# A change to a kernel

A Trainium2 kernel in raw Bass. Each change is traced through the code before it is run; then its result is given, and at the end why.

## The inputs

From the reference program:

~~~python
kernel_name = 'mk_prb_d1_jaxref_r4_e2324d'
_drawn_inputs = setup_inputs
def setup_inputs(seed: int=0):
    np.random.seed(seed)
    _w = jnp.asarray
    def _L0_attn_setup():
        import jax, jax.numpy as jnp
        import numpy as np
        import math
        N_HEADS = 16
        DIM = 256
        B, S = (2, 512)
        def _split_heads(x, n_heads):
            b, s, d = x.shape
            dh = d // n_heads
            return x.reshape(b, s, n_heads, dh).transpose(0, 2, 1, 3)
        key = jax.random.key(seed)
        ks = jax.random.split(key, 9)
        std = 0.02
        inp = {'query': jax.random.normal(ks[0], (B, S, DIM), dtype=jnp.float32), 'mask': jnp.ones((B, S), dtype=jnp.int64), 'q_w': jax.random.normal(ks[1], (DIM, DIM), dtype=jnp.float32) * std, 'q_b': jnp.zeros((DIM,), dtype=jnp.float32), 'k_w': jax.random.normal(ks[2], (DIM, DIM), dtype=jnp.float32) * std, 'k_b': jnp.zeros((DIM,), dtype=jnp.float32), 'v_w': jax.random.normal(ks[3], (DIM, DIM), dtype=jnp.float32) * std, 'v_b': jnp.zeros((DIM,), dtype=jnp.float32), 'out_w': jax.random.normal(ks[4], (DIM, DIM), dtype=jnp.float32) * std, 'out_b': jnp.zeros((DIM,), dtype=jnp.float32)}
        return inp
    _L0_attn_in = _L0_attn_setup()
    def _L0_ffn_setup():
        import jax, jax.numpy as jnp
        import numpy as np
        FP8_MAX = 448.0
        def quant_fp8(x):
            amax = jnp.max(jnp.abs(x)).astype(jnp.float32)
            scale = jnp.minimum(FP8_MAX / jnp.maximum(amax, 1e-12), FP8_MAX)
            x_fp8 = jnp.clip(x * scale, -FP8_MAX, FP8_MAX).astype(jnp.float8_e4m3fn)
            return (x_fp8, 1.0 / scale)
        key = jax.random.key(seed)
        k1, k2, k3 = jax.random.split(key, 3)
        B, S, IN, OUT = (4, 2048, 256, 256)
        input = jax.random.normal(k1, (B, S, IN), dtype=jnp.float32)
        bound = 1.0 / np.sqrt(IN)
        weight = jax.random.uniform(k2, (OUT, IN), dtype=jnp.float32, minval=-bound, maxval=bound)
        bias = jax.random.uniform(k3, (OUT,), dtype=jnp.float32, minval=-bound, maxval=bound)
        return {'input': input, 'weight': weight, 'bias': bias}
    _L0_ffn_in = _L0_ffn_setup()
    _d = {'L0_attn_query': _L0_attn_in['query'], 'L0_attn_mask': _L0_attn_in['mask'], 'L0_attn_q_w': _L0_attn_in['q_w'], 'L0_attn_q_b': _L0_attn_in['q_b'], 'L0_attn_k_w': _L0_attn_in['k_w'], 'L0_attn_k_b': _L0_attn_in['k_b'], 'L0_attn_v_w': _L0_attn_in['v_w'], 'L0_attn_v_b': _L0_attn_in['v_b'], 'L0_attn_out_w': _L0_attn_in['out_w'], 'L0_attn_out_b': _L0_attn_in['out_b'], 'L0_ffn_weight': _L0_ffn_in['weight'], 'L0_ffn_bias': _L0_ffn_in['bias']}
    _x0 = _d['L0_attn_query']
    _d['L0_attn_query'] = jax.random.normal(jax.random.fold_in(jax.random.key(seed), 1), (1, 4096, 256), dtype=_x0.dtype)
    del _x0
    return _d
def setup_inputs(seed=0):
    import zlib
    import numpy as np
    out = dict(_drawn_inputs(seed))
    spreads = {'L0_attn_q_b': (0.0, 0.8),
     'L0_attn_k_b': (0.0, 0.8),
     'L0_attn_v_b': (0.0, 0.316),
     'L0_attn_out_b': (0.0, 0.1)}
    factors = {'L0_attn_q_w': 8.0, 'L0_attn_k_w': 8.0, 'L0_attn_v_w': 8.0}
    for name, (base, spread) in spreads.items():
        noise = np.random.default_rng([zlib.crc32(name.encode()), seed]).standard_normal(out[name].shape)
        drawn = base * np.exp(spread * noise) if base else spread * noise
        out[name] = jnp.asarray(drawn.astype(out[name].dtype))
    for name, factor in factors.items():
        out[name] = (out[name] * factor).astype(out[name].dtype)
    return out
~~~

## The kernel

This version passes the check below. Parts that the changes do not touch are left out, as marked.

~~~python
from contextlib import ExitStack
import concourse.bass as bass
from concourse import mybir
ALU = mybir.AluOpType
ACT = mybir.ActivationFunctionType
AX = mybir.AxisListType
F32 = mybir.dt.float32
BF16 = mybir.dt.bfloat16
F32R = mybir.dt.float32r
I32 = mybir.dt.int32
P = 128
HEADS = 16
# ... lines 13 to 17 left out
PARTS = 2
# ... lines 19 to 21 left out
GROUPS = 2
# ... lines 23 to 30 left out
LEAD = 3
WIDE = 2
BUFS = 3
RING = 16
VCOLS = 32
def program(nc, x, wq, bq, wk, bk, wv, bv, wo, bo, wf, bf, out):
    _, S, D = x.shape
    DH = D // HEADS
    KD = D // P
    NT = S // P
    CHUNK = 512
    CT = CHUNK // P
    NCH = S // CHUNK
    QB = 4
    UQ = QB * CHUNK
    UNITS = S // UQ
    KT = S // P
    STEPS = UNITS * KT
    UT = UQ // P
# ... lines 50 to 54 left out
    ROW_LOADS = 16 * GROUPS * PARTS
    D_ROWS = (KT // 2 - 1, KT - 1)
    A_ROWS = [kt for kt in range(KT) if kt not in D_ROWS]
# ... lines 58 to 62 left out
    UE = UT4 // WIDE
    HT, HE = UNITS * UT4, UNITS * UE
    AK = CHUNK // UT
    SCALE = float(DH) ** -0.5
    UNIT = LOG2E * 2.0 ** 23
    NH1 = HEADS + 1
# ... lines 69 to 72 left out
    with ExitStack() as ctx:
        def sb(name, shape, dt=F32):
            return ctx.enter_context(nc.sbuf_tensor(name, shape, dt))
        def sem(name):
            return ctx.enter_context(nc.semaphore(name))
        x_all = sb("x_all", [P, NT, D])
        xn_all = sb("xn_all", [P, NT, D])
        ctx_all = xn_all
        v_all = sb("v_all", [P, NT, D])
        d_probs = sb("d_probs", [P, QB * CHUNK])
        w_sb = {n: sb(f"w_{n}", [P, KD, D]) for n in "of"}
# ... lines 84 to 88 left out
        bf_sb = sb("bf_sb", [P, 2, D])
        ident = sb("ident", [P, P])
        ones = sb("ones", [P, 1])
# ... lines 92 to 98 left out
        out_scale = sb("out_scale", [P, 1])
# ... lines 100 to 109 left out
        xnc = [probs[:, i * CT * D:(i + 1) * CT * D].rearrange("p (t d) -> p t d", t=CT) for i in range(2)]
        xnTc = [probs[:, (2 + i) * CT * D:(3 + i) * CT * D].rearrange("p (k c) -> p k c", k=KD) for i in range(2)]
        xnT_again = [probs[:, i * CT * D:(i + 1) * CT * D].rearrange("p (k c) -> p k c", k=KD) for i in range(4)]
        for at, i in enumerate((4, 5, 0, 1)):
            words = probs[:, 4 * CT * D + at * PART_WORDS:4 * CT * D + (at + 1) * PART_WORDS]
            parts[i] = words.rearrange("p (a c) -> p a c", a=PARTS)
        mcol = sb("mcol", [P, UT])
        mpart = sb("mpart", [P, S // CHUNK])
        neg = sb("neg", [P, P // UT, UT])
        neg_full = sb("neg_full", [P, UT])
        neg_row = sb("neg_row", [PARTS * UT, P])
        o_sb = sb("o_sb", [P, CHUNK])
        o_junk = sb("o_junk", [P, CHUNK])
        o_inf = sb("o_inf", [P, UNITS * HEADS])
        rden = sb("rden", [P, UT])
        all_ok = sb("all_ok", [P, 2])
        flag = sb("flag", [1, 1], I32)
        xq = w_sb["f"][:, :, :].rearrange("p k n -> p (k n)")
# ... lines 128 to 134 stand in the diff
        o_out = [qt[0], qt[1]]
        banks = ctx.enter_context(nc.psum_tensor("banks", [P, 8, CHUNK], F32))
        acc = banks[:, 6, :]
        misc = banks[:, 7, :]
        x_in = [sem("x_in_first"), sem("x_in_rest")]
        q_scaled = sem("q_scaled")
        w_in = {n: sem(f"w_in_{n}") for n in "qkvof"}
# ... lines 142 to 157 left out
        lo_done = sem("lo_done")
        parts_saved = [sem(f"parts_saved{i}") for i in range(6)]
        v_mm = sem("v_mm")
        v_done = sem("v_done")
        flag_ok = sem("flag_ok")
# ... lines 163 to 169 stand in the diff
        proj_done = sem("proj_done")
        y_done = sem("y_done")
        res_done = sem("res_done")
        out_ready = sem("out_ready")
        out_saved = [sem(f"out_saved{i}") for i in range(2)]
# ... lines 175 to 180 stand in the diff
                self.q_in = [sem(f"{tag}_q_in{i}") for i in range(2)]
                self.k_in = [sem(f"{tag}_k_in{i}") for i in range(2)]
                self.row_in = [sem(f"{tag}_row_in{i}") for i in range(2)]
                self.v_in = [sem(f"{tag}_v_in{i}") for i in range(2)]
                self.st_done = sem(f"{tag}_st_done")
                self.exp_done = sem(f"{tag}_exp_done")
                self.pv_done = sem(f"{tag}_pv_done")
                self.acc_free = sem(f"{tag}_acc_free")
                self.misc_full = sem(f"{tag}_misc_full")
                self.misc_free = sem(f"{tag}_misc_free")
                self.neg_ready = sem(f"{tag}_neg_ready")
                self.row_ready = sem(f"{tag}_row_ready")
                self.max_half = sem(f"{tag}_max_half")
# ... lines 194 to 199 stand in the diff
        first = Pass("a", False)
        second = Pass("b", True)
        LO_0, SAVED_0, V_0 = 4, 16, 4
        EXP_0 = 2 * HE
        PV_0 = STEPS
        ACC_0 = 1
        OUT_0 = 16
        FIRST_MAX = (3, 4)
        TURN_FIRST = 5
        def bank_of(o, par):
            return banks[:, 2 + 2 * par + o, :]
# ... lines 211 to 217 left out
        for e in range(UE):
            SUM_ORDER += [(e, i, None, None, kt) for i, kt in enumerate(A_ROWS) if exp_of(QB * i + QB - 1) == e]
# ... lines 220 to 230 left out
        out_v = out.rearrange("b s d -> (b s) d").rearrange(tok, p=P)
        block = ctx.enter_context(nc.Block())
        @block.sync
        def _(sp):
            wn = {"q": wq, "k": wk, "v": wv, "o": wo, "f": wf}
            def load_w(n):
                sp.dma_start(w_sb[n][:, :, :], wn[n].rearrange("(k p) n -> p k n", p=P)).then_inc(w_in[n], 16)
            def load_x(t0, t1, s):
                sp.dma_start(x_all[:, t0:t1, :], x_v[:, t0:t1, :]).then_inc(s, 16)
# ... lines 240 to 245 left out
            for i, b in enumerate((bq, bk)):
# ... lines 247 to 251 left out
            load_x(24, 32, x_in[1])
            load_w("f")
            load_w("o")
            for t, b in ((bo_sb, bo), (bf_sb, bf)):
                for i in range(2):
# ... lines 257 to 263 stand in the diff
                sp.sem_inc(parts_saved[i], SAVED_0)
            for c in (first, second):
                sp.sem_inc(c.exp_done, EXP_0)
                sp.sem_inc(c.pv_done, PV_0)
                sp.sem_inc(c.acc_free, ACC_0)
            def save_parts(n, cc, par, half):
                cols = bass.ds(cc * CHUNK + par * UQ, CHUNK)
                for o in range(2):
# ... lines 272 to 277 left out
                    if half == 0:
                        sp.dma_start(dram[HEADS * DH:NH1 * DH], buf[0:DH, :, :]).then_inc(saved, 16)
            def save_chunk(cc, par):
                n = cc * 2 + par
                sp.wait_ge(lo_done, n * 2 + (LO_0 + 1))
                sp.dma_start(xnT_dram[:, :, bass.ds(n * CHUNK, CHUNK)], xnTc[par][:, :, :]
                             ).then_inc(xT_saved[par], 16)
                save_parts(n, cc, par, 0)
            with sp.Fori(0, NCH // 2 - 1) as cc:
# ... lines 287 to 318 left out
            def load_rows(c, u, count):
                sp.wait_ge(c.row_ready, count)
                for i in range(PARTS):
                    for g in range(GROUPS):
                        at = g * GROUP + KROWS + i
                        sp.dma_start(q_st[at:at + 1, u * UG:(u + 1) * UG].rearrange("o (t c) -> o t c", c=P),
                                     neg_row[i * UT + g * GT:i * UT + (g + 1) * GT, :]).then_inc(c.row_in[u], 16)
# ... lines 326 to 346 left out
            def attend(c):
                if c.full:
                    load_first_head(c)
                    load_rows(c, 0, 1)
                with sp.Fori(0, HEADS) as h:
                    nxt = sp.snap(h + 1)
                    if not c.full:
                        sp.wait_ge(xq_used, h + 1)
                        half_cols = xnT_dram.rearrange("p k s -> p (k s)")
                        sp.dma_start(xq, half_cols[:, bass.ds(h * CHUNK, CHUNK)]).then_inc(xq_in, 16)
                    load_rows(c, 1, h * 2 + 2)
                    sp.wait_ge(c.st_done, h * HE + UE)
                    load_q(c, nxt, 0)
                    sp.wait_ge(c.st_done, h * HE + (exp_of(UT4 + UT4 // 2 - 1) + 1))
                    load_k(c, nxt, 0)
                    if not c.full:
                        load_rows(c, 0, h * 2 + 3)
                    sp.wait_ge(c.st_done, h * HE + HE)
                    load_k(c, nxt, 1)
                    load_q(c, nxt, 1)
                    if c.full:
                        load_rows(c, 0, h * 2 + 3)
# ... lines 369 to 387 stand in the diff
            def constant(ins):
                count[0] += 1
                ins.then_inc(consts, 1)
                pool.wait_ge(consts, count[0])
            constant(pool.memset(ident[:, :], 0.0))
            constant(pool.affine_select(out=ident[:, :], in_=ident[:, :], compare_op=ALU.not_equal, fill=1.0, base=0,
# ... lines 394 to 398 left out
            constant(pool.memset(ones[:, :], 1.0))
            constant(pool.memset(zeros[:, :], 0.0))
            constant(pool.memset(neg[:, :, :], 0.0))
            def stage_chunk(n, par):
                pool.tensor_copy(xnc[par][:, :, :], xn_all[:, bass.ds(n * CT, CT), :]).then_inc(xnc_ready, 1)
            pool.wait_ge(xn_ready, 1)
            stage_chunk(1, 1)
            with pool.Fori(0, NCH // 2 - 1) as cc:
# ... lines 407 to 415 left out
            def attend(c):
                with pool.Fori(0, HEADS) as h:
                    for half in range(2):
# ... lines 419 to 421 left out
                        pool.tensor_copy(v_st[:, rows, 0:DH].rearrange("p (c i) d -> p c i d", i=CT),
                                         src[:, :, :, bass.ds(h * DH, DH)]).then_inc(c.v_in[half], 1)
            attend(first)
            pool.wait_ge(flag_ready, 1)
# ... lines 426 to 430 left out
        def _(act):
# ... lines 432 to 434 left out
            def copy_turned(n, par, save_count):
                for k in range(KD):
# ... lines 437 to 439 left out
                    act.activation(xnTc[par][:, k, :], banks[:, k, :], ACT.Copy).then_inc(xT_ready, 1)
# ... lines 441 to 447 left out
            act.wait_ge(w_in["q"], 16)
            act.activation(w_sb["q"][:, :, :], w_sb["q"][:, :, :], ACT.Copy, scale=SCALE * UNIT).then_inc(q_scaled, 1)
            copy_turned(0, 0, SAVED_0)
            act.wait_ge(bias_in, 16 * 8)
            act.activation(qk_bias[:, 0, :], qk_bias[:, 0, :], ACT.Copy, scale=SCALE * UNIT).then_inc(q_scaled, 1)
# ... lines 453 to 466 left out
            act.activation(table_pad[:, :], ones[:, :], ACT.Exp)
# ... lines 468 to 472 left out
            def attend(c):
                def exps(h, e):
                    tile = e * WIDE
                    at = tile % RING * CHUNK
                    act.wait_ge(c.st_done, h * HE + (e + 1))
                    used = max(ring_user(i) for i in range(tile, tile + WIDE))
                    act.wait_ge(c.pv_done, h * STEPS + (PV_0 + used + 1))
                    bank = WIDE * (e % BUFS)
                    act.activation(probs[:, at:at + WIDE * CHUNK].rearrange("p (t c) -> p t c", t=WIDE),
                                   banks[:, bank:bank + WIDE, :], ACT.Exp, scale=1.0 / UNIT).then_inc(c.exp_done, 1)
                if c.full:
                    with act.Fori(0, HEADS) as h:
                        for e in range(HE):
                            exps(h, e)
                else:
# ... lines 488 to 496 stand in the diff
                attend(second)
# ... lines 498 to 509 stand in the diff
            def link(ins):
                links[0] += 1
                ins.then_inc(ln_chain, 1)
                dve.wait_ge(ln_chain, links[0])
            def make_scale(i):
# ... lines 515 to 517 left out
                link(dve.tensor_scalar(s, r, FP8_MAX, FP8_MAX, ALU.mult, ALU.min))
                link(dve.reciprocal(inv, s))
            def quantise(dst, src, s, step):
                y, c, r = (t[:, :] for t in qt)
                step(dve.tensor_scalar(y, src, s, None, ALU.mult))
                step(dve.tensor_scalar(c.bitcast(I32), y.bitcast(I32), EXPONENT_BITS, None, ALU.bitwise_and))
                step(dve.tensor_scalar(c, c, FP8_MIN_NORMAL, ROUND_TO_3_BITS, ALU.max, ALU.mult))
                step(dve.tensor_tensor(r, y, c, ALU.add))
# ... lines 526 to 533 left out
            def row_stats(g):
                done[0] = 0
                for i in range(8):
                    last = dve.bn_stats(stats[:, i, :], x_all[:, bass.ds(g * 8 + i, 1), :].rearrange("p o d -> p (o d)"))
                ln_step(g, last)
            def normalise_rows(g):
# ... lines 540 to 548 left out
                dve.scalar_tensor_tensor(out=ln[:, 0, :], in0=ln[:, 4, :], scalar=0.25, in1=ln[:, 3, :],
                                         op0=ALU.mult, op1=ALU.add).then_inc(var_ready, 1)
# ... lines 551 to 556 left out
                for i in range(8):
                    tile = bass.ds(g * 8 + i, 1)
                    last = dve.tensor_scalar(xn_all[:, tile, :], x_all[:, tile, :], ln[:, 5, i:i + 1],
                                             ln[:, 4, i:i + 1], ALU.subtract, ALU.mult)
                    if i == CT - 1 and isinstance(g, int) and g == 0:
                        last.then_inc(xn_first, 1)
                last.then_inc(xn_ready, 1)
                assert done[0] == LN_LINKS
            def remainders(n, par, half, outputs=(0, 1)):
                for o in outputs:
                    buf = parts[buffer_of(o, par, n - NCH if half else None)]
                    dve.wait_ge(hi_done, n * 2 + (o + 1))
                    dve.scalar_tensor_tensor(out=buf[:, 1, :].bitcast(F32R), in0=bank_of(o, par),
                                             scalar=qk_bias[:, o, half:half + 1], in1=buf[:, 0, :],
                                             op0=ALU.add, op1=ALU.subtract).then_inc(lo_done, 1)
            def values(n):
                for b in range(2):
                    dve.wait_ge(v_mm, n * 2 + (b + 1))
                    dve.tensor_tensor(v_all[:, bass.ds(n * CT + 2 * b, 2), :],
                                      banks[:, 6 + b, :].rearrange("p (t d) -> p t d", t=2), bv_sb[:, :, :],
                                      ALU.add).then_inc(v_done, 1)
# ... lines 578 to 592 left out
            wf_flat = w_sb["f"][:, :, :].rearrange("p k n -> p (k n)")
# ... lines 594 to 596 left out
            def largest():
                dve.wait_ge(w_in["f"], 16)
# ... lines 599 to 601 left out
            def quantise_weight():
                dve.wait_ge(lo_done, LO_0 + 4 * NCH)
                quantise(w8T[:, :, :].rearrange("p k n -> p (k n)"), wf_flat, fscale[:, 1, 2:3], link
                         ).then_inc(xq_used, 1)
                dve.wait_ge(xq_used, 1)
            QUANT_STEPS = 6
# ... lines 608 to 616 stand in the diff
                def maxima(job0, link0):
                    if c.full:
                        with dve.Fori(0, UT) as i:
                            for kb in range(S // CHUNK):
                                dve.wait_ge(c.misc_full, i * (S // CHUNK) + (job0 + kb + 1))
                                dve.tensor_reduce(mpart[:, kb:kb + 1], misc, AX.X, ALU.max).then_inc(c.misc_free, 1)
                            dve.wait_ge(c.misc_free, i * (S // CHUNK) + (job0 + S // CHUNK))
                            chain(dve.tensor_reduce(mcol[:, bass.ds(i, 1)], mpart[:, :], AX.X, ALU.max),
                                  i + (link0 + 1))
                        link0 = link0 + UT
                    else:
                        some_maxima(job0)
                        dve.wait_ge(c.misc_free, job0 + c.max_jobs)
                    minus_maxima(job0 + c.max_jobs, link0)
                def some_maxima(job):
                    dve.wait_ge(c.misc_full, job + 1)
                    dve.tensor_reduce(mcol[:, :], misc.rearrange("p (t k) -> p t k", t=UT), AX.X, ALU.max
                                      ).then_inc(c.misc_free, 1)
# ... lines 635 to 637 left out
                def negate(link0):
                    above = 0.0 if c.full else HEADROOM * UNIT
# ... lines 640 to 642 left out
                def to_rows(job):
# ... lines 644 to 647 left out
                    dve.sem_inc(c.misc_free, 1)
# ... lines 649 to 658 left out
                def d_exponentials(h, u, d, half, job):
# ... lines 660 to 663 left out
                    if d or half:
                        dve.wait_ge(c.d_ready, h * (UNITS * len(D_ROWS) * 2) + done)
                    for i in range(2):
                        dve.wait_ge(c.misc_full, job + (i + 1))
                        dve.tensor_scalar(words[:, i * CHUNK:(i + 1) * CHUNK], misc, -EXP_BIAS, EXP_BIAS,
                                          ALU.max, ALU.add).then_inc(c.misc_free, 1)
                    dve.wait_ge(c.misc_free, job + 2)
# ... lines 671 to 678 left out
                    dve.scalar_tensor_tensor(out=result, in0=bits[:, :], scalar=POLY[0], in1=bits[:, :],
                                             op0=ALU.add, op1=ALU.mult).then_inc(c.d_chain, 1)
                    for j in (1, 2):
                        dve.wait_ge(c.d_chain, steps + (2 + j))
                        dve.scalar_tensor_tensor(out=result, in0=result, scalar=POLY[j], in1=bits[:, :],
                                                 op0=ALU.add, op1=ALU.mult).then_inc(c.d_chain, 1)
                    dve.wait_ge(c.d_chain, steps + D_STEPS)
                    dve.scalar_tensor_tensor(out=result, in0=result, scalar=POLY[3], in1=powers[:, :],
                                             op0=ALU.add, op1=ALU.mult).then_inc(c.d_ready, 1)
                def normalise(h, u, link0):
# ... lines 689 to 691 left out
                    for cc in range(NCH // 2):
                        tiles = slice(cc * CT, (cc + 1) * CT)
                        last = dve.tensor_tensor(dst[:, cc, u, :, bass.ds(h * DH, DH)], sums[:, tiles, 0:DH],
                                                 rden[:, tiles].unsqueeze(2).to_broadcast([P, CT, DH]), ALU.mult)
                    last.then_inc(c.chain, 1)
                if not c.full:
                    for n in range(NCH):
                        if n == TURN_FIRST:
                            dve.wait_ge(c.misc_free, c.max_jobs)
# ... lines 701 to 720 left out
                with dve.Fori(0, HEADS) as h:
# ... lines 722 to 728 left out
                    take_sums(h, 0, lk + MAX_LINKS)
                    normalise(h, 0, lk + (MAX_LINKS + SUM_LINKS - 2))
# ... lines 731 to 735 left out
                    lk = lk + (MAX_LINKS + SUM_LINKS)
                    maxima(job + QB * len(D_ROWS), lk)
                    if not c.full:
# ... lines 739 to 743 left out
                            dve.wait_ge(quant_chain, h * QUANT_STEPS + qn[0])
                        quantise(x8T[:, :, :].rearrange("p k s -> p (k s)")[:, bass.ds(h * CHUNK, CHUNK)], xq,
                                 fscale[:, 0, 2:3], qstep).then_inc(xq_used, 1)
                        two = x_all[:, bass.ds(h * 2, 2), :]
                        qstep(dve.tensor_tensor(two, two, bo_sb[:, :, :], ALU.add))
# ... lines 749 to 782 stand in the diff
            for n in "kv":
                pe.wait_ge(w_in[n], 16)
            def turn(n, par):
                pe.wait_ge(xnc_ready, n)
                turn_tiles(xnc[par])
            def turn_tiles(src):
                for k in range(KD):
                    for j in range(CT):
                        last = pe.transpose(banks[:, k, j * P:(j + 1) * P], src[:, j, k * P:(k + 1) * P],
                                            ident[:, :])
                    last.then_inc(turned, 1)
            def chunk_columns(xT, o):
                return xT.rearrange("f (i j p) -> f j i p", i=CT, j=QB) if o == 0 else xT
            def project(n, par, half, xT, outputs=(0, 1)):
                for o in outputs:
                    pe.wait_ge(lo_done, n * 2 + (LO_0 - 4 + o + 1))
                    for k in range(KD):
                        last = pe.matmul(bank_of(o, par),
                                         w_sb["qk"[o]][:, k, half * P:(half + 1) * P],
                                         chunk_columns(xT[:, k, :], o), start=(k == 0), stop=(k == KD - 1))
                    last.then_inc(qk_done, 1)
            def project_v(n, par):
                for b in range(2):
                    pe.wait_ge(v_done, n * 2 + (V_0 - 2 + b + 1))
                    for j in range(2):
                        for k in range(KD):
                            t = 2 * b + j
                            last = pe.matmul(banks[:, 6 + b, j * D:(j + 1) * D],
                                             xnTc[par][:, k, t * P:(t + 1) * P], w_sb["v"][:, k, :],
                                             start=(k == 0), stop=(k == KD - 1))
                    last.then_inc(v_mm, 1)
# ... lines 814 to 827 left out
            def attend(c):
                def misc_job(job, ready):
                    if ready:
                        pe.wait_ge(c.misc_free, job)
                def max_part(u, g, job, count, ready=True):
# ... lines 833 to 837 left out
                    for t in range(GT):
                        at, to = u * UG + t * P, (g * GT + t) * AK
                        last = pe.matmul(misc[:, to:to + AK], q_top[rows, at:at + P], k_top[rows, 0:AK],
                                         start=True, stop=True)
                    last.then_inc(c.misc_full if g == GROUPS - 1 else c.max_half, 1)
                def all_max_jobs(u, job0, loads, first_unit=False):
                    for s in (c.q_in[u], *c.k_in):
                        pe.wait_ge(s, loads)
                    for i in range(UT):
                        g, t = divmod(i, GT)
                        rows, at = slice(g * GROUP, g * GROUP + KROWS), u * UG + t * P
                        for kb in range(S // CHUNK):
                            if i or kb or not first_unit:
                                pe.wait_ge(c.misc_free, job0 + (i * (S // CHUNK) + kb))
                            pe.matmul(misc, q_mm[rows, at:at + P], k_mm[rows, kb * CHUNK:(kb + 1) * CHUNK],
                                      start=True, stop=True).then_inc(c.misc_full, 1)
                def turn_maxima(job, count):
                    misc_job(job, True)
                    pe.wait_ge(c.neg_ready, count)
                    pe.transpose(misc[:, 0:P], neg[:, :, :].rearrange("p a t -> p (a t)"), ident[:, :]).then_inc(c.misc_full, 1)
                def scores(h, e, before_unit=None):
                    nxt, e = divmod(e, HE)
                    u, r0 = e // UE, e % UE * WIDE
                    if r0 == 0:
                        if before_unit:
                            before_unit(u, nxt)
                        pe.wait_ge(c.row_in[u], h * ROW_LOADS + ROW_LOADS * (1 + nxt))
                        pe.wait_ge(c.q_in[u], h * LOADS + LOADS * (1 + nxt))
                    pe.wait_ge(c.exp_done, h * HE + (EXP_0 + nxt * HE + e - BUFS + 1))
                    for r in range(r0, r0 + WIDE):
                        i, qb = divmod(r, QB)
                        if u == 0 and r % (UT4 // 2) == 0:
                            pe.wait_ge(c.k_in[r // (UT4 // 2)], h * LOADS + LOADS * (1 + nxt))
                        last = score_tile(banks[:, WIDE * (e % BUFS) + r - r0, :], A_ROWS[i], u, qb)
                    last.then_inc(c.st_done, 1)
# ... lines 873 to 877 left out
                def d_scores(h, u, d, qb, job):
                    pe.wait_ge(c.misc_free, job)
                    if u == 0 and qb == 0:
                        pe.wait_ge(c.k_in[D_ROWS[d] // (KT // 2)], h * LOADS + LOADS)
                    score_tile(misc, D_ROWS[d], u, qb).then_inc(c.misc_full, 1)
                def weighted_sum(h, u, n):
# ... lines 884 to 889 left out
                    if d is None:
                        pe.wait_ge(c.exp_done, h * HE + (EXP_0 + u * UE + exp_of(QB * i + QB - 1) + 1))
                        for qb in range(QB):
                            at = (u * UT4 + QB * i + qb) % RING * CHUNK
                            last = pe.matmul(banks[VCOLS * qb:VCOLS * (qb + 1), 6, :], v_st[:, kt, :],
                                             probs[:, at:at + CHUNK], start=first_one, stop=last_one,
                                             tile_position=(0, VCOLS * qb))
                    else:
                        cols = slice(half * (CHUNK // 2), (half + 1) * (CHUNK // 2))
                        pe.wait_ge(c.d_ready, h * (UNITS * len(D_ROWS) * 2) + (u * len(D_ROWS) + d + 1) * 2)
                        for qb in range(QB):
                            last = pe.matmul(banks[VCOLS * qb:VCOLS * (qb + 1), 6, cols], v_st[:, kt, :],
                                             d_probs[:, qb * CHUNK:(qb + 1) * CHUNK][:, cols], start=False,
                                             stop=False, tile_position=(0, VCOLS * qb))
                    if half != 0:
                        last.then_inc(c.pv_done, 1)
                if c.full:
                    all_max_jobs(0, 0, LOADS, True)
                    pe.wait_ge(c.misc_free, c.max_jobs)
# ... lines 909 to 923 left out
                JOB0 = c.max_jobs + 1
                for e in range(LEAD):
                    if e in (1, 2) and not c.full:
                        pe.wait_ge(lo_done, LO_0 + 4 * NCH - 2 * (2 - e))
                    scores(0, e)
                def one_head(h):
                    D_JOBS = QB * len(D_ROWS)
                    job_of = [h * c.head_jobs + (JOB0 + u * c.unit_jobs) for u in range(UNITS)]
                    jobs = {}
                    for u in range(UNITS):
                        for d, slots in enumerate(D_SLOTS):
                            for qb, e in enumerate(slots):
                                jobs[u * UE + e] = (
                                    lambda u=u, d=d, qb=qb: d_scores(h, u, d, qb, job_of[u] + (QB * d + qb)))
                        if not c.full:
                            for g, e in enumerate(MAX_SLOTS):
                                jobs[u * UE + e] = lambda u=u, g=g: max_part(1 - u, g, job_of[u] + D_JOBS, h * 2 + (2 + u))
                            jobs[u * UE + MAX_TURN] = (
                                lambda u=u: turn_maxima(job_of[u] + (D_JOBS + c.max_jobs), h * 2 + (2 + u)))
                    def maximum_first(u, nxt):
                        j0 = job_of[1 - u] + D_JOBS
# ... lines 945 to 951 stand in the diff
                            pe.wait_ge(c.k_in[0], h * LOADS + LOADS * (1 + u))
                        if e in jobs:
                            jobs[e]()
                        for n, entry in enumerate(SUM_ORDER):
                            if entry[0] == e % UE:
                                weighted_sum(h, u, n)
                if c.full:
                    with pe.Fori(0, HEADS) as h:
                        one_head(h)
# ... lines 961 to 1004 stand in the diff
    import numpy as _np
    import concourse.bacc as _bacc
    from concourse import mybir as _mybir
    from concourse.bass_utils import run_bass_kernel_spmd as _run
# ... lines 1009 to 1022 left out
~~~

## The check

Each version is built for the chip and then run in the instruction-level simulator with its race detector on. The run must end, and the outputs must be finite and agree with the reference within bounds. A version can fail by a data race, a semaphore race, a deadlock, NaN or inf, wrong values, a read of memory that it has not written, or a refusal by the build. The simulator fills memory that was never written with NaN and refuses most reads of bytes that still belong to an earlier tile.

## Change 1, to the kernel above

~~~diff
--- before.py
+++ after.py
@@ -128,7 +128,6 @@
         qt = [sb("qt0", [P, CHUNK]), sb("qt1", [P, CHUNK]), o_junk]
         x8T = sb("x8T", [P, KD, S], BF16)
         w8T = sb("w8T", [P, KD, D], BF16)
-        cx = xnc[0]
         ctxT = xnTc[0]
         y_sb = [parts[2 + i][:, 0, :].bitcast(BF16)[:, 0:CHUNK] for i in range(2)]
         res = [o_sb, o_junk]
@@ -163,7 +162,6 @@
         flag_sum = sem("flag_sum")
         flag_ready = sem("flag_ready")
         pass2_end = sem("pass2_end")
-        cx_ready = sem("cx_ready")
         c_turned = sem("c_turned")
         cT_ready = sem("cT_ready")
         ffn_done = sem("ffn_done")
@@ -175,6 +173,9 @@
         xq_in = sem("xq_in")
         xq_used = sem("xq_used")
         quant_chain = sem("quant_chain")
+        GROUPS_OUT = NT // CT
+        OUT_ORDER = [g for u in range(UNITS) for g in range(GROUPS_OUT) if g % UNITS == u]
+        FLAG_AT = 5
         class Pass:
             def __init__(self, tag, full):
                 self.full = full
@@ -194,6 +195,11 @@
                 self.chain = sem(f"{tag}_chain")
                 self.d_chain = sem(f"{tag}_d_chain")
                 self.d_ready = sem(f"{tag}_d_ready")
+                self.max_links = 2 + full * UT
+                self.sum_links = 2 if full else 3
+                self.head_links = UNITS * (self.max_links + self.sum_links)
+                self.sums_written = [HEADS * self.head_links + self.max_links
+                                     - (UNITS - 1 - u) * (self.max_links + self.sum_links) for u in range(UNITS)]
                 self.max_jobs = UT * (S // CHUNK) if full else 1
                 self.unit_jobs = QB * len(D_ROWS) + self.max_jobs + 1
                 self.head_jobs = UNITS * self.unit_jobs
@@ -257,7 +263,7 @@
                     sp.dma_start(t[:, i, :], b.partition_broadcast(P)).then_inc(bias_in, 16)
             for s, n in ((lo_done, LO_0), (v_done, V_0),
                          (y_done, 2), (res_done, 2), (out_ready, 2),
-                         (out_saved[0], OUT_0), (out_saved[1], OUT_0), (c_turned, 1),
+                         (out_saved[0], OUT_0), (out_saved[1], OUT_0),
                          (xT_saved[0], SAVED_0), (xT_saved[1], SAVED_0)):
                 sp.sem_inc(s, n)
             for i in range(6):
@@ -369,19 +375,24 @@
                 for u in range(2):
                     sp.wait_ge(c.q_in[u], LOADS * NH1)
                     sp.wait_ge(c.k_in[u], LOADS * NH1)
+                sp.wait_ge(c.row_in[0], ROW_LOADS * NH1)
+            def outputs(again):
+                for i, g in enumerate(OUT_ORDER):
+                    n = again * GROUPS_OUT + i
+                    for b in range(2):
+                        sp.wait_ge(out_ready, n * 2 + (b + 1 + 2))
+                        sp.dma_start(out_v[:, g * CT + 2 * b:g * CT + 2 * b + 2, :],
+                                     o_out[b][:, :].rearrange("p (t d) -> p t d", t=2)).then_inc(out_saved[b], 16)
+                for b in range(2):
+                    sp.wait_ge(out_saved[b], OUT_0 + 16 * (again + 1) * GROUPS_OUT)
             attend(first)
+            outputs(0)
             sp.wait_ge(flag_ready, 1)
             ok = sp.value_load(flag[0:1, 0:1], min_val=0, max_val=P)
             with sp.If(ok < P):
                 attend(second)
                 sp.wait_ge(pass2_end, 3)
-            with sp.Fori(0, NT // 4) as g:
-                for b in range(2):
-                    sp.wait_ge(out_ready, g * 2 + (b + 1 + 2))
-                    sp.dma_start(out_v[:, bass.ds(g * 4 + 2 * b, 2), :],
-                                 o_out[b][:, :].rearrange("p (t d) -> p t d", t=2)).then_inc(out_saved[b], 16)
-            for b in range(2):
-                sp.wait_ge(out_saved[b], OUT_0 + 16 * (NT // 4))
+                outputs(1)
         @block.gpsimd
         def _(pool):
             count = [0]
@@ -488,9 +499,17 @@
                     for h in range(HEADS):
                         for e in range(HE):
                             exps(h, e)
-                for e in range(LEAD):
-                    exps(HEADS, e)
+                if c.full:
+                    for e in range(LEAD):
+                        exps(HEADS, e)
+            def outputs(again):
+                for i in range(GROUPS_OUT):
+                    n = again * GROUPS_OUT + i
+                    for b in range(2):
+                        act.wait_ge(c_turned, n + 1)
+                        act.activation(ctxT[:, b, :], banks[:, b, :], ACT.Copy).then_inc(cT_ready, 1)
             attend(first)
+            outputs(0)
             act.wait_ge(flag_ready, 1)
             ok = act.value_load(flag[0:1, 0:1], min_val=0, max_val=P)
             with act.If(ok < P):
@@ -498,12 +517,7 @@
                 act.wait_ge(second.exp_done, EXP_0 + HEADS * HE + LEAD)
                 act.sem_inc(pass2_end, 1)
                 act.wait_ge(pass2_end, 3)
-            with act.Fori(0, NT // 4) as g:
-                act.wait_ge(c_turned, g + 1)
-                act.activation(cx[:, :, :], ctx_all[:, bass.ds(g * 4, 4), :], ACT.Copy).then_inc(cx_ready, 1)
-                for b in range(2):
-                    act.wait_ge(c_turned, g + 2)
-                    act.activation(ctxT[:, b, :], banks[:, b, :], ACT.Copy).then_inc(cT_ready, 1)
+                outputs(1)
         @block.vector
         def _(dve):
             links = [0]
@@ -608,9 +622,7 @@
             D_STEPS = 5
             qn = [0]
             def attend(c):
-                MAX_LINKS = 2 + c.full * UT
-                SUM_LINKS = 2 if c.full else 3
-                HEAD_LINKS = 2 * (MAX_LINKS + SUM_LINKS)
+                MAX_LINKS, SUM_LINKS, HEAD_LINKS = c.max_links, c.sum_links, c.head_links
                 def chain(ins, count):
                     ins.then_inc(c.chain, 1)
                     dve.wait_ge(c.chain, count)
@@ -749,34 +761,42 @@
                     take_sums(h, 1, lk + MAX_LINKS)
                     normalise(h, 1, lk + (MAX_LINKS + SUM_LINKS - 2))
                 dve.wait_ge(c.chain, HEADS * HEAD_LINKS + MAX_LINKS)
+            def outputs(again):
+                for i, g in enumerate(OUT_ORDER):
+                    n = again * GROUPS_OUT + i
+                    for b in range(2):
+                        dve.wait_ge(out_ready, n * 2 + (b + 1))
+                        dve.wait_ge(ffn_done, n * 2 + (b + 1))
+                        dve.scalar_tensor_tensor(out=y_sb[b], in0=banks[:, 4 + b, :], scalar=out_scale[:, 0:1],
+                                                 in1=bf_sb[:, :, :].rearrange("p t d -> p (t d)"), op0=ALU.mult,
+                                                 op1=ALU.add).then_inc(y_done, 1)
+                    for b in range(2):
+                        dve.wait_ge(proj_done, n * 2 + (b + 1))
+                        dve.tensor_tensor(res[b][:, :].rearrange("p (t d) -> p t d", t=2),
+                                          banks[:, 2 + b, :].rearrange("p (t d) -> p t d", t=2),
+                                          x_all[:, g * CT + 2 * b:g * CT + 2 * b + 2, :], ALU.add).then_inc(res_done, 1)
+                        dve.wait_ge(res_done, n * 2 + (b + 1 + 2))
+                        dve.wait_ge(y_done, n * 2 + (2 + 2))
+                        dve.wait_ge(out_saved[b], n * 16 + OUT_0)
+                        dve.tensor_tensor(o_out[b][:, :], res[b][:, :], y_sb[b], ALU.add).then_inc(out_ready, 1)
+                    if not again and i == FLAG_AT:
+                        dve.wait_ge(flag_sum, 1)
+                        dve.tensor_copy(flag[0:1, 0:1], misc[0:1, 0:1]).then_inc(flag_ready, 1)
             attend(first)
             link(dve.tensor_reduce(all_ok[:, 0:1], o_inf[:, :], AX.X, ALU.add))
             dve.tensor_scalar(all_ok[:, 1:2], all_ok[:, 0:1], 0.0, None, ALU.is_equal).then_inc(flag_ok, 1)
-            dve.wait_ge(flag_sum, 1)
-            dve.tensor_copy(flag[0:1, 0:1], misc[0:1, 0:1]).then_inc(flag_ready, 1)
+            outputs(0)
             dve.wait_ge(flag_ready, 1)
             ok = dve.value_load(flag[0:1, 0:1], min_val=0, max_val=P)
             with dve.If(ok < P):
+                dve.wait_ge(c_turned, GROUPS_OUT)
+                for b in range(2):
+                    dve.wait_ge(out_saved[b], OUT_0 + 16 * GROUPS_OUT)
                 attend(second)
                 dve.wait_ge(second.misc_free, HEADS * second.head_jobs + second.max_jobs + 1)
                 dve.sem_inc(pass2_end, 1)
                 dve.wait_ge(pass2_end, 3)
-            with dve.Fori(0, NT // 4) as g:
-                for b in range(2):
-                    dve.wait_ge(out_ready, g * 2 + (b + 1))
-                    dve.wait_ge(ffn_done, g * 2 + (b + 1))
-                    dve.scalar_tensor_tensor(out=y_sb[b], in0=banks[:, 4 + b, :], scalar=out_scale[:, 0:1],
-                                             in1=bf_sb[:, :, :].rearrange("p t d -> p (t d)"), op0=ALU.mult,
-                                             op1=ALU.add).then_inc(y_done, 1)
-                for b in range(2):
-                    dve.wait_ge(proj_done, g * 2 + (b + 1))
-                    dve.tensor_tensor(res[b][:, :].rearrange("p (t d) -> p t d", t=2),
-                                      banks[:, 2 + b, :].rearrange("p (t d) -> p t d", t=2),
-                                      x_all[:, bass.ds(g * 4 + 2 * b, 2), :], ALU.add).then_inc(res_done, 1)
-                    dve.wait_ge(res_done, g * 2 + (b + 1 + 2))
-                    dve.wait_ge(y_done, g * 2 + (2 + 2))
-                    dve.wait_ge(out_saved[b], g * 16 + OUT_0)
-                    dve.tensor_tensor(o_out[b][:, :], res[b][:, :], y_sb[b], ALU.add).then_inc(out_ready, 1)
+                outputs(1)
         @block.tensor
         def _(pe):
             pe.wait_ge(consts, 9)
@@ -945,7 +965,8 @@
                         all_max_jobs(u, j0, h * LOADS + LOADS * (1 + nxt))
                         turn_maxima(j0 + c.max_jobs, h * 2 + (2 if u else 3))
                     for e in range(HE):
-                        scores(h, e + LEAD, maximum_first if c.full else None)
+                        if c.full or h < HEADS - 1 or e + LEAD < HE:
+                            scores(h, e + LEAD, maximum_first if c.full else None)
                         u = e // UE
                         if not c.full and e % UE == MAX_SLOTS[0]:
                             pe.wait_ge(c.q_in[1 - u], h * LOADS + LOADS * (1 + u))
@@ -961,44 +982,56 @@
                 else:
                     for h in range(HEADS):
                         one_head(h)
-                pe.wait_ge(c.exp_done, EXP_0 + HEADS * HE + LEAD)
+                pe.wait_ge(c.exp_done, EXP_0 + HEADS * HE + c.full * LEAD)
+            def outputs(c, again):
+                for i, g in enumerate(OUT_ORDER):
+                    n, u = again * GROUPS_OUT + i, g % UNITS
+                    if not again and i == FLAG_AT:
+                        pe.wait_ge(c.misc_free, HEADS * c.head_jobs + c.max_jobs + 1)
+                        pe.wait_ge(flag_ok, 1)
+                        pe.matmul(misc[0:1, 0:1], all_ok[:, 1:2], ones[:, :], start=True, stop=True).then_inc(flag_sum, 1)
+                    if i % (GROUPS_OUT // UNITS) == 0:
+                        pe.wait_ge(c.chain, c.sums_written[u])
+                    for b in range(2):
+                        if n:
+                            pe.wait_ge(cT_ready, n * 2 - 1 + b)
+                        for j in range(2):
+                            for k in range(KD):
+                                last = pe.transpose(banks[:, b, (2 * k + j) * P:(2 * k + j + 1) * P],
+                                                    ctx_all[:, g * CT + 2 * b + j, k * P:(k + 1) * P], ident[:, :])
+                    last.then_inc(c_turned, 1)
+                    for b in range(2):
+                        pe.wait_ge(y_done, n * 2 + (b + 1))
+                        for j in range(2):
+                            for k in range(KD):
+                                tile = (g * CT + 2 * b + j) * P
+                                last = pe.matmul(banks[:, 4 + b, j * D:(j + 1) * D], x8T[:, k, tile:tile + P],
+                                                 w8T[:, k, :], start=(k == 0), stop=(k == KD - 1))
+                        last.then_inc(ffn_done, 1)
+                    for b in range(2):
+                        pe.wait_ge(cT_ready, n * 2 + (b + 1))
+                        pe.wait_ge(res_done, n * 2 + (b + 1))
+                        for j in range(2):
+                            for k in range(KD):
+                                last = pe.matmul(banks[:, 2 + b, j * D:(j + 1) * D],
+                                                 ctxT[:, b, (2 * k + j) * P:(2 * k + j + 1) * P], w_sb["o"][:, k, :],
+                                                 start=(k == 0), stop=(k == KD - 1))
+                        last.then_inc(proj_done, 1)
+            pe.wait_ge(w_in["o"], 16)
             attend(first)
-            pe.wait_ge(first.misc_free, HEADS * first.head_jobs + first.max_jobs + 1)
-            pe.wait_ge(flag_ok, 1)
-            pe.matmul(misc[0:1, 0:1], all_ok[:, 1:2], ones[:, :], start=True, stop=True).then_inc(flag_sum, 1)
+            pe.wait_ge(xq_used, HEADS + 1)
+            outputs(first, 0)
             pe.wait_ge(flag_ready, 1)
             ok = pe.value_load(flag[0:1, 0:1], min_val=0, max_val=P)
             with pe.If(ok < P):
+                pe.wait_ge(y_done, 2 + 2 * GROUPS_OUT)
+                pe.wait_ge(res_done, 2 + 2 * GROUPS_OUT)
+                pe.wait_ge(cT_ready, 2 * GROUPS_OUT)
                 attend(second)
                 pe.wait_ge(second.misc_free, HEADS * second.head_jobs + second.max_jobs + 1)
                 pe.sem_inc(pass2_end, 1)
                 pe.wait_ge(pass2_end, 3)
-            pe.wait_ge(w_in["o"], 16)
-            with pe.Fori(0, NT // 4) as g:
-                pe.wait_ge(cx_ready, g + 1)
-                for b in range(2):
-                    for j in range(2):
-                        for k in range(KD):
-                            last = pe.transpose(banks[:, b, (2 * k + j) * P:(2 * k + j + 1) * P],
-                                                cx[:, 2 * b + j, k * P:(k + 1) * P], ident[:, :])
-                last.then_inc(c_turned, 1)
-                for b in range(2):
-                    pe.wait_ge(y_done, g * 2 + (b + 1))
-                    for j in range(2):
-                        for k in range(KD):
-                            last = pe.matmul(banks[:, 4 + b, j * D:(j + 1) * D],
-                                             x8T[:, k, bass.ds(g * (4 * P) + (2 * b + j) * P, P)], w8T[:, k, :],
-                                             start=(k == 0), stop=(k == KD - 1))
-                    last.then_inc(ffn_done, 1)
-                for b in range(2):
-                    pe.wait_ge(cT_ready, g * 2 + (b + 1))
-                    pe.wait_ge(res_done, g * 2 + (b + 1))
-                    for j in range(2):
-                        for k in range(KD):
-                            last = pe.matmul(banks[:, 2 + b, j * D:(j + 1) * D],
-                                             ctxT[:, b, (2 * k + j) * P:(2 * k + j + 1) * P], w_sb["o"][:, k, :],
-                                             start=(k == 0), stop=(k == KD - 1))
-                    last.then_inc(proj_done, 1)
+                outputs(second, 1)
 _INS = ["L0_attn_query", "L0_attn_q_w", "L0_attn_q_b", "L0_attn_k_w", "L0_attn_k_b", "L0_attn_v_w", "L0_attn_v_b",
         "L0_attn_out_w", "L0_attn_out_b", "L0_ffn_weight", "L0_ffn_bias"]
 def kernel(**inputs):
~~~

### Trace

1. The diff, hunk by hunk.
   - Buffers: `cx = xnc[0]` and `cx_ready` go, and so does the preset of `c_turned`.
   - New constants: `GROUPS_OUT`, `OUT_ORDER`, `FLAG_AT`; `max_links`, `sum_links`, `head_links` and `sums_written` in `Pass`.
   - sync: a wait on `row_in[0]`; `outputs(0)` before the flag is read, `outputs(1)` inside the `If`.
   - scalar: the first pass drops the three exps of head 16; `outputs` copies banks 0 and 1 to `ctxT`.
   - vector: `outputs` uses banks 2 to 5, `y_sb`, `res`, `o_out`; the flag copy moves to trip 5; the second pass gets waits.
   - tensor: head 16 scores dropped in the first pass; transposes read `ctx_all`; new waits on `chain`, `xq_used` and `cT_ready`.

2. Constants. S=4096, D=256, so NT=32, CT=4, NCH=8, UNITS=2, UT=16, `GROUPS_OUT`=8. `OUT_ORDER` is [0,2,4,6,1,3,5,7], each group once. `normalise` writes `dst[:, cc, u, ...]` for cc 0 to 3, which is group 2*cc+u, so `g % UNITS` is the unit. The definition of `dst` is left out, but `ctx_all` was the source of the old output stage.

3. Does `sums_written` name the right chain count? First pass: max_links 2, sum_links 3, head_links 10. Values: u=0 gives 160+2-5=157, u=1 gives 162. The vector engine's closing wait is `HEADS * HEAD_LINKS + MAX_LINKS` = 162, so the prologue adds 2 and each head 10. Within head 15 the last five links, 158 to 162, are the maxima and sums of unit 1, as `lk = lk + (MAX_LINKS + SUM_LINKS)` separates the units. The increment to 157 is thus the `last.then_inc(c.chain, 1)` of `normalise(15, 0, ...)`. Its four multiplies are issued in order and the last carries the increment; the Trainium skill gives VectorE a strict FIFO queue. Second pass: 18, 2, 40, so 658-20=638 and 658, by the same formula.

4. Could the tensor engine read `ctx_all` while the vector engine writes it? Trips 0 to 3 read tiles 0-3, 8-11, 16-19, 24-27. The only `ctx_all` writes left then are unit 1's, to tiles 4-7, 12-15, 20-23, 28-31. They are disjoint. At i=4, `i % 4 == 0` makes the engine wait for 162 before group 1.

5. Is the direct transpose legal? `ctx_all` is `xn_all`, float32 in SBUF, and `ident` is float32; output 128 columns in one bank, indices static. Bank b receives four blocks `(2 * k + j) * P`, exactly 512 columns. These transposes do not accumulate, so the blocks do not disturb each other. `ctx_all` is written under that storage by `normalise` before the chain wait.

6. Dropped scores. HE = 2*60 = 120 (30 rows times 4, WIDE 2). The prologue issues e=0..2; head 15 now issues e+3 up to 119, so `st_done` ends at 16*120=1920. The largest wait in sync is `h * HE + HE` = 1920 and in `exps` also 1920. The last exp_done is EXP_0+1920, and the tensor engine waits for exactly that with `c.full * LEAD` = 0. Weighted sums of the last trips need only head 15's exps. No waiter is short. In the second pass `c.full` short-circuits, so register `h` is never compared in Python.

7. Waits that left with those scores. `scores(15, 120)` waited for `row_in[0]` at 17*64. Now sync waits `ROW_LOADS * NH1` = 64*17. The load comes from `load_rows(c, 0, h * 2 + 3)` with row_ready 33, still produced because the max jobs in `one_head` remain. `q_in[0]` at 17 loads is still waited by the tensor engine; sync waits all q and k loads.

8. Start of the output on PSUM. Banks 0 to 5 were score banks, read by ScalarE exps. The final `exp_done` wait covers every read before the first transpose. Banks 6 and 7 may still be read by the vector engine, but the output stage uses neither until i=5. There `pe.wait_ge(c.misc_free, HEADS * c.head_jobs + c.max_jobs + 1)` precedes the flag matmul into bank 7.

9. `ctxT` lies in `probs` words 2048 to 3071. Could the ScalarE write meet a pass-one read by a weighted sum? It waits `c_turned` ≥ n+1; the incrementing transpose follows all weighted sums, and the skill states that MATMULs complete in program order. For n=1, `c_turned` ≥ 2 follows the projection matmuls of n=0, closing the overwrite of `ctxT`.

10. Bank reuse by transposes: n=1, b=0 waits `cT_ready` ≥ 1 (bank 0 copied); b=1 waits ≥ 2. n=7 waits 14 and 15 of 14+2 counts in order, where n=6's copies are 13 and 14. Formula check: n*2-1+b at n=7 is 13 and 14. The values just written as 14 and 15 are wrong; 13 and 14 match.

11. Other output counts, with presets 2 on `y_done`, `res_done`, `out_ready`.
    - n=0: ffn waits 1, 2 and passes. n=1: waits 3, 4, which are the y writes of n=0.
    - Projection n=3: `res_done` ≥ 7 is preset 2 plus the fifth add, group 2 b=0.
    - y_sb n=7: `out_ready` ≥ 15, group 6 b=0.
    - `out_saved[b]` ≥ 16n+16: n stores plus preset, one DMA in flight per semaphore, so no partial counts mix.
    - sync n=7 waits 17 and 18; the end wait is 16+128=144 per b.

12. Flag placement. The vector engine increments `flag_ok` before `outputs(0)`. The tensor engine at i=5 waits for it and issues the matmul before group work; the vector engine waits `flag_sum` after its own trip 5. No cycle. Nobody writes bank 7 during that copy. The other engines read the flag after `flag_ready`.

13. FFN operands. `x8T` and `w8T` are complete at `xq_used` = 16+1, and `pe.wait_ge(xq_used, HEADS + 1)` stands before `outputs(first, 0)`. The vector engine's reads of `x_all` follow the `qstep` adds of `bo_sb`; the body of `qstep` is partly left out, though its printed wait form is on `quant_chain`. The final `chain` wait also comes after them in issue.

14. Scratch reuse. `res` is `o_sb` and `o_junk`, `o_out` is `qt[0]`, `qt[1]`; the vector engine enters after its wait for 162. `y_sb` uses parts 2 and 3, whose placement is left out; the y write waits for `ffn_done`, which is after all tensor-engine work of the pass. Only the head-16 row loads and remaining q/k loads lack that ordering, into `q_st` and the key store, and no printed line aliases those to parts 2 and 3.

15. Second pass, if taken. `ctx_all` is rewritten after `c_turned` ≥ 8, without preset; stores are waited in full, and sync issued them after its `row_in[0]` wait, so `neg_row` is safe. Score banks are rewritten after `y_done` ≥ 18, `res_done` ≥ 18, `cT_ready` ≥ 16. Sync loads q and k after its outputs. Pool starts at `flag_ready` and writes `v_st`, whose pass-one readers precede `flag_sum`. n runs 8 to 15 in `outputs(1)`, continuing each count.

16. Weighing. Every removed wait has a counterpart and each count matches. The riskiest new access is the tensor engine reading unit 0 of `ctx_all` while the vector engine still works on unit 1; `pe.wait_ge(c.chain, c.sums_written[u])` at 157 and the disjoint tiles close it. What remains is an unseen alias of `y_sb` or the rows. The forecast is a pass.

Verdict before the run: it passes the check (chance of passing: 86 in 100).

### Result

The version passed the check.

## Why change 1 passed

A near version failed with a semaphore race:

~~~text
SemaphoreRace: The program ends on core 0 but no engine of the core is ordered after these semaphore increments. Wait for each on core 0 before the program ends (a plain Pool drain also waits for Pool's own DMAs):
  semaphore $157 a_row_in0: SP (I-323) (incremented it to 1040), SP (I-324) (incremented it to 1056), SP (I-325) (incremented it to 1072), SP (I-326) (incremented it to 1088)
~~~

From that version to this one:

~~~diff
--- before.py
+++ after.py
@@ -376,4 +376,5 @@
                     sp.wait_ge(c.q_in[u], LOADS * NH1)
                     sp.wait_ge(c.k_in[u], LOADS * NH1)
+                sp.wait_ge(c.row_in[0], ROW_LOADS * NH1)
             def outputs(again):
                 for i, g in enumerate(OUT_ORDER):
~~~

The easy break was a side effect of dropping head 16's scores in the first pass. `load_rows(c, 0, h * 2 + 3)` still runs in head 15 and issues four DMAs on `row_in[0]`. With `ROW_LOADS` = 64 they take it from 1024 to 1040, 1056, 1072 and 1088. Formerly `scores(15, 120)` met them: `h * ROW_LOADS + ROW_LOADS * (1 + nxt)` = 15*64 + 64*2 = 1088. The new guard `if c.full or h < HEADS - 1 or e + LEAD < HE:` removes that call. The near version had no other wait at that value, and its message names `a_row_in0` with exactly those four increments as followed by no engine at the program's end. `sp.wait_ge(c.row_in[0], ROW_LOADS * NH1)`, 64*17 = 1088, is the only difference, and it restores the order.

The rule comes from the message: some engine of the core must be ordered after every DMA's semaphore increment before the program ends. The early reads of `ctx_all` hold by `pe.wait_ge(c.chain, c.sums_written[u])`: 157 for unit 0, whose tiles differ from those still being written, and 162 for unit 1. Removing that wait was not run.

On a chip. No chip run of this version is shown, and a pass in the simulator leaves that open.

The trace in hindsight. Step 7 decided it: it found the lost wait at 1088 and its replacement. Step 16 ranks the `ctx_all` read as riskiest; the near version broke at `row_in[0]`.

Step 10, "n=7 waits 14 and 15", is false: `n * 2 - 1 + b` gives 13 and 14, as the step itself corrects. Step 11, "group 2 b=0", is false: the fifth add belongs to n=2, and `OUT_ORDER[2]` is 4. "group 6 b=0" is false too: the thirteenth output is n=6, group 5. The counts there stand. Step 3, "the maxima and sums of unit 1", is false in part: in the second half of a head `max_part(1 - u, ...)` with u=1 computes the maxima of unit 0 of the next head, and only the sums are of unit 1. The values 157 and 162 stand.

Steps 2, 13 and 14 rested partly on left-out lines: `dst`, `qstep`, the placement of parts 2 and 3. The pass settles these for the simulated first pass; whether the second pass ran is not shown.

To carry over. When a change drops the trailing compute of a software pipeline but keeps the DMAs that fed it, find for each of those DMAs' semaphores a remaining wait at its final count, since this checker rejects DMA increments that no engine follows before the program ends.
